# A change to a kernel

A Trainium2 kernel in Tile. Each change is traced through the code before it is run; then its result is given, and at the end why.

## The inputs

From the reference program:

~~~python
kernel_name = 'mk_adj_preln_d2_adj_512_122af1'
def setup_inputs(seed: int = 0):
    np.random.seed(seed)
    _w = jnp.asarray
    def _rec_inputs():
        import jax
        import jax.numpy as jnp
        _gk = jax.random.key(seed)
        x = -0.0002928 + 1 * jax.random.normal(jax.random.fold_in(_gk, 1), (3327, 512), jnp.float32)
        _a = jax.random.bernoulli(jax.random.fold_in(_gk, 2), 0.00480914, (3327, 3327))
        _a = jnp.logical_or(_a, jnp.swapaxes(_a, -1, -2))
        _a = jnp.logical_or(_a, jnp.eye(3327, dtype=bool))
        _af = _a.astype(jnp.float32)
        _af = _af * jax.random.uniform(jax.random.fold_in(_gk, 3), (3327, 3327), jnp.float32, 0.05, 5.41998)
        adj = _af
        return x, adj
    x, adj = _rec_inputs()
    def _L0_gnn_setup():
        import jax, jax.numpy as jnp
        import numpy as np
        N = 8192
        D = 512
        key = jax.random.key(seed)
        ks = jax.random.split(key, 6)
        s = 1.0 / np.sqrt(D)
        return {'x': jax.random.normal(ks[0], (N, D), jnp.float32), 'spatial_encoding': jax.random.normal(ks[1], (N, N), jnp.float32), 'edge_encoding': jax.random.normal(ks[2], (N, N), jnp.float32), 'Wq': jax.random.normal(ks[3], (D, D), jnp.float32) * s, 'bq': jnp.zeros((D,), jnp.float32), 'Wk': jax.random.normal(ks[4], (D, D), jnp.float32) * s, 'bk': jnp.zeros((D,), jnp.float32), 'Wv': jax.random.normal(ks[5], (D, D), jnp.float32) * s, 'bv': jnp.zeros((D,), jnp.float32)}
    _L0_gnn_all = _L0_gnn_setup()
    _L0_gnn_in = {k: v for k, v in _L0_gnn_all.items() if k in ('Wq', 'bq', 'Wk', 'bk', 'Wv', 'bv', )}
    del _L0_gnn_all
    def _L1_gnn_setup():
        import jax, jax.numpy as jnp
        import numpy as np
        N = 4096
        D_IN = 512
        D_OUT = 512
        key = jax.random.key(seed)
        k1, k2, k3 = jax.random.split(key, 3)
        X = jax.random.normal(k1, (N, D_IN), dtype=jnp.float32)
        A = jax.random.uniform(k2, (N, N), dtype=jnp.float32)
        W = jax.random.normal(k3, (D_OUT, D_IN), dtype=jnp.float32) * (1.0 / np.sqrt(D_IN))
        return {'X': X, 'A': A, 'W': W}
    _L1_gnn_all = _L1_gnn_setup()
    _L1_gnn_in = {k: v for k, v in _L1_gnn_all.items() if k in ('W', )}
    del _L1_gnn_all
    return {
        "x": x,
        "adj": adj,
        "L0_gnn_Wq": _L0_gnn_in["Wq"],
        "L0_gnn_bq": _L0_gnn_in["bq"],
        "L0_gnn_Wk": _L0_gnn_in["Wk"],
        "L0_gnn_bk": _L0_gnn_in["bk"],
        "L0_gnn_Wv": _L0_gnn_in["Wv"],
        "L0_gnn_bv": _L0_gnn_in["bv"],
        "L1_gnn_W": _L1_gnn_in["W"],
    }
~~~

## The kernel

This version passes the check below. Parts that the changes do not touch are left out, as marked.

~~~python
import itertools
import math
from contextlib import ExitStack, contextmanager
import concourse.bass as bass
import concourse.tile as tile
from concourse import mybir
from concourse.masks import make_identity
from concourse._compat import with_exitstack
F32 = mybir.dt.float32
AF = mybir.ActivationFunctionType
ALU = mybir.AluOpType
AX = mybir.AxisListType
P = 128
# ... lines 14 to 17 left out
ORDER = ("p5", "p1", "p6", "p7", "p2", "p3", "p4")
B_OF = {"p1": "B11", "p2": "B21", "p3": "B22", "p4": "T4", "p5": "T1", "p6": "T2", "p7": "T3"}
A_OF = {"p1": "A11", "p2": "A12", "p3": "S4", "p4": "A22", "p5": "S1", "p6": "S2", "p7": "S3"}
SUMS = ("S3", "S1", "S2", "S4")
HALF = 13
PAIRS = 6
# ... lines 24 to 44 left out
):
    nc = tc.nc
    NP, D = x.shape
    DC = D // P
    NT = NP // P
    scale = 1.0 / math.sqrt(D)
    E = D // 2
    arena = ctx.enter_context(tc.tile_pool(name="arena", bufs=1))
    banks = ctx.enter_context(tc.tile_pool(name="banks", bufs=1, space=bass.MemoryType.PSUM))
    def large(k, shape, name):
        return arena.tile(shape, F32, name=name, tag=f"large{k}")
    def mid(k, shape, name):
        return arena.tile(shape, F32, name=name, tag=f"mid{k}")
    def half(k, shape, name):
        return arena.tile(shape, F32, name=name, tag=f"half{k}")
    def bank(k, name):
        return banks.tile([P, BW], F32, name=name, tag=f"bank{k}")
    def ring(*slots):
        turn = itertools.cycle(slots)
# ... lines 64 to 68 left out
    def in_order(*engines):
        traced = nc.cur_bb.bb.instructions
        before = traced[-1]
        yield
        begin = next(k for k in reversed(range(len(traced))) if traced[k] is before) + 1
        last = {}
        for ins in traced[begin:]:
            if ins.engine in engines:
                if ins.engine in last:
                    tc.add_manual_dep(ins, last[ins.engine].name,
                                      mybir.DependencyInfo(mybir.DependencyClass.NoSync, mybir.DependencyReason.DATA),
                                      reason="in_order")
                last[ins.engine] = ins
    const = ctx.enter_context(tc.tile_pool(name="const", bufs=1))
    dram = ctx.enter_context(tc.tile_pool(name="dram", bufs=1, space=bass.MemoryType.DRAM))
# ... lines 84 to 105 left out
    rowd = [[dram.tile([P, D], F32, name=f"row{g}_{i}") for i in range(NT)] for g in range(3)]
    normd = {k: [dram.tile([1, 2 * 4 * P], F32, name=f"norm{m}_{k}") for m in range(2)] for k in range(4)}
    t2d = [[dram.tile([P, 4, P], F32, name=f"t2{g}_{t}") for t in range(PAIRS + 1)] for g in range(3)]
    def four_sums(o, g):
        yield nc.vector.tensor_add(o[:, 0:2], g[:, 0:4:3], g[:, 1:2].to_broadcast([P, 2, g.shape[-1]]))
        yield nc.vector.tensor_add(o[:, 2], o[:, 1], g[:, 0])
        yield nc.vector.tensor_add(o[:, 3], o[:, 2], g[:, 2])
    def four_differences(b, first=0):
        if first == 0:
            yield nc.vector.tensor_sub(b[4], b[0], b[1])
        yield nc.vector.tensor_add(b[5], b[3], b[4])
        yield nc.vector.tensor_sub(b[6], b[1], b[3])
        yield nc.vector.tensor_sub(b[7], b[2], b[5])
# ... lines 119 to 121 left out
    def norm(src, kept=None):
        st = small.tile([P, 6], F32, name="st")
        nc.vector.bn_stats(st, src)
        mv = small.tile([P, 2], F32, name="mv") if kept is None else kept
        nc.vector.bn_aggr(mv, st)
        ve = small.tile([P, 1], F32, name="ve")
        nc.vector.tensor_scalar(ve, mv[:, 1:2], EPS, None, op0=ALU.add)
        rstd = small.tile([P, 1], F32, name="rstd") if kept is None else kept[:, 1:2]
        nc.gpsimd.tensor_tensor(rstd, ve, mhalf, op=ALU.pow)
        def bias():
# ... lines 132 to 134 left out
        return rstd, bias
    PACKS = ((0, 4), (4, 3), (7, 3), (10, 3))
    TURN = (1, 2, 0, 3)
    A = {"m1": 0, "p2": 1, "p4": 2, "p5": 3, "p6": 4, "p7": 5, "p3": 6}
    B = {"m1": 0, "p2": 2, "p3": 3, "p5": 4, "p6": 5, "p7": 6, "p4": 7}
    hp = [large(k, [P, 7, 2, n * P], f"hp{k}") for k, (_, n) in enumerate(PACKS)]
    def h_of(t, product, c):
        k = next(k for k, (a, n) in enumerate(PACKS) if a <= t < a + n)
        o = (t - PACKS[k][0]) * P
        return hp[k][:, A[product], c, o : o + P]
    def psum_ring(*ks):
        turn = itertools.cycle(ks)
        return lambda name: bank(next(turn), name)
    x_bank, y_bank, z_bank, tp_bank = psum_ring(0, 1), psum_ring(2, 3), psum_ring(4, 5), psum_ring(6, 7)
    class Chain:
        before = None
        def __init__(self, product, first, more, last):
# ... lines 152 to 154 left out
            product(Z, "p5", True)
            first(3, Z, -1)
            product(X, "p2", True)
            more(0, X)
            product(Y, "p6", False)
            first(1, Y, -1)
            Chain.finish()
            product(Z, "p3", False)
            more(1, Z)
            product(Y, "p7", False)
            more(3, Y)
            def rest():
                product(Y, "p4", False)
                first(2, Y, 1)
                last()
            Chain.before = rest
# ... lines 171 to 186 left out
    for c in range(DC):
# ... lines 188 to 191 left out
        if c > 0:
            for (_, i), queue in zip(order[2 * c - 2 : 2 * c], (nc.sync, nc.scalar)):
# ... lines 194 to 198 left out
    idle = bank(5, "idle")
    for _ in range(8):
        nc.tensor.matmul(idle[:, :P], zero, zero, start=True, stop=True)
    def h_transposed(k, tp_bank=tp_bank):
        a, n = PACKS[k]
        for _, i in (o for o in order if o[0] == k):
            xt = first.pop(i) if i in first else load_x(i)
            rstd, bias = norm(xt)
            ht = n_ring([P, D], "ht")
            nc.scalar.activation(ht, xt, AF.Relu, bias=bias(), scale=rstd)
            nc.sync.dma_start(rowd[0][ROW[i]], ht)
# ... lines 210 to 219 left out
            yield
# ... lines 221 to 226 left out
    class Turned:
        def __init__(self, k):
# ... lines 229 to 231 left out
            for _, i in (o for o in order if o[0] == k):
                xt = load_x(i)
                rstd, bias = norm(xt, stats[:, :, i // HALF * n + i % HALF - a])
                ht = n_ring([P, D], "ht")
                nc.scalar.activation(ht, xt, AF.Relu, bias=bias(), scale=rstd)
                self.row = nc.sync.dma_start(rowd[0][ROW[i]], ht)
            self.stats = stats
        def turn(self):
            k, stats, n = self.k, self.stats, PACKS[self.k][1]
            pt, by_row = tp_bank("tp"), half(3, [P, P], "by_row")
            for m in range(2):
                nc.tensor.transpose(pt[: 2 * n, m * P : (m + 1) * P], stats[:, m], ident)
                rows = by_row[32 * m : 32 * m + 2 * n]
                nc.scalar.copy(rows, pt[: 2 * n, m * P : (m + 1) * P])
                nc.sync.dma_start(normd[k][m][0, : 2 * self.w].rearrange("(i p) -> i p", p=P), rows)
        def load(self):
# ... lines 248 to 250 left out
            for y, blocks in enumerate(((a11, a12), (self.other, a22))):
                c0 = ROW[y * HALF + PACKS[k][0]] * P
                xs = xT[:, c0 : c0 + w].rearrange("(z c p) e -> z p c e", z=2, p=P)
                for z, to in enumerate(blocks):
                    after(nc.sync.dma_start(to, xs[z]), self.row)
            self.norms = []
            for m in range(2):
                self.norms.append(half(m, [P, 2, BW], "norms")[:, :, :w])
                self.loaded = nc.sync.dma_start(
                    self.norms[m], normd[k][m][0:1, : 2 * w].rearrange("a (y e) -> a y e", y=2).to_broadcast([P, 2, w]))
        def parts(self):
            o, (a11, a12, a22, s1, s2, s3, s4) = self.other, (hp[self.k][:, j] for j in range(7))
            mean, by = ([e[:, y : y + 1].to_broadcast([P, 2, self.w]) for y in range(2)] for e in self.norms)
            nc.gpsimd.tensor_sub(a11, a11, mean[0])
            nc.gpsimd.tensor_sub(a12, a12, mean[0])
            def scaled(v, y):
                return nc.vector.scalar_tensor_tensor(v, v, 0.0, by[y], op0=ALU.max, op1=ALU.mult)
            yield nc.vector.tensor_sub(a22, a22, mean[1])
            yield scaled(a22, 1)
            yield nc.vector.tensor_sub(o, o, mean[1])
            yield scaled(o, 1)
            yield nc.vector.tensor_add(s1, a22, o)
            yield scaled(a11, 0)
            yield nc.vector.tensor_add(s2, s1, a11)
            yield scaled(a12, 0)
            yield nc.vector.tensor_add(s4, a12, s2)
            yield nc.vector.tensor_add(s3, a11, o)
    def project_q(k, beside=iter(()), late=0):
# ... lines 279 to 281 left out
        places = itertools.count()
        def place():
            if next(places) >= late:
                next(beside, None)
        def chain(o):
            def product(ps, name, start):
                for c in range(2):
                    nc.tensor.matmul(ps[:, :w], M[B[name]][:, c, o * P : (o + 1) * P], hp[k][:, A[name], c],
                                     start=start and c == 0, stop=c == 1, skip_group_check=True)
            def first(j, ps, sign):
                d = 2 * (j % 2) + o
                nc.scalar.activation(qs[j][:, o, :w], ps[:, :w], AF.Identity, bias=u[:, d : d + 1], scale=float(sign))
                place()
            def more(j, ps):
                nc.vector.tensor_add(qs[j][:, o, :w], qs[j][:, o, :w], ps[:, :w])
                place()
            def last():
# ... lines 299 to 305 left out
            Chain(product, first, more, last)
        for o in range(2):
            chain(o)
    ps = [bank(k, "mm") for k in range(DC)]
    begun = h_transposed(TURN[0], psum_ring(6, 7, 4, 5))
    weighed = half(12, [P, D], "weighed")
    for c in range(DC):
        if c == DC - 1:
            for _ in itertools.islice(begun, 4):
# ... lines 315 to 317 left out
        else:
            nc.vector.scalar_tensor_tensor(weighed, w_k[c // 2][:, c % 2], bq_sb[:, c : c + 1], weighed,
                                           op0=ALU.mult, op1=ALU.add)
# ... lines 321 to 323 left out
    for r in range(DC):
        for z in range(2):
            turned = -scale if r < 2 and z == 0 else scale
            nc.scalar.mul(M[2 * (r // 2) + z][:, r % 2], ps[r][:, z * E : (z + 1) * E], turned)
    nc.vector.scalar_tensor_tensor(M[4], M[0], -1.0, M[1], op0=ALU.mult, op1=ALU.subtract)
# ... lines 329 to 332 left out
    pu = bank(0, "pu")
    for r in range(DC):
        nc.tensor.matmul(pu[:, r : r + 1], weighed[:, r * P : (r + 1) * P], ones, start=True, stop=True)
    nc.vector.tensor_scalar(u, pu[:, :DC], scale, None, op0=ALU.mult)
# ... lines 337 to 344 left out
    with in_order(nc.vector.engine):
        parts = fourth.parts()
        project_q(TURN[2], parts, 4)
        for _ in parts:
# ... lines 349 to 365 left out
    def more_queries(n, qt):
        wd = Q[groups[n][0]]
        qt += [half(k, [P, 2, Q[0]], "qt")[:, :, :wd] for k in q_slots[n % 2][4:]]
        for _ in four_differences(qt):
            yield
        nc.scalar.mul(qt[0], qt[0], -1.0)
        yield
    def adjacency(s, q, t):
        wd, c = Q[s], q * Q[s]
        g = [take([P, 2, Q[0]], f"g{k}")[:, :, :wd] for k, take in enumerate(g_rings)]
# ... lines 376 to 380 left out
    class Pair:
# ... lines 382 to 386 left out
        def to(self, dst):
            return dst[self.s][self.t][:, :, self.c : self.c + self.wd]
        def sum_of_adjacency(self, m):
# ... lines 390 to 393 left out
            parts = ((0, 0), (0, 1)) if m == 0 else ((1, 1), (0, 1))
            nc.vector.tensor_add(o, *(g[k][:, y] for k, y in parts))
            for k, y in parts:
# ... lines 397 to 399 left out
            if m == 1:
                nc.sync.dma_start(self.to(sumd)[:, 0:2], self.o)
        def multiply(self, qt):
            wd, g = self.wd, self.g
            a = [g[0][:, 0], g[0][:, 1], g[1][:, 0], g[1][:, 1]]
            def product(ps, name, start):
                for k in range(2):
                    nc.tensor.matmul(ps[:, :wd], h_of(self.t, name, k), qt[B[name]][:, k], start=start and k == 0,
                                     stop=k == 1, skip_group_check=True)
            def first(n, ps, sign):
                nc.vector.scalar_tensor_tensor(a[n], a[n], 2.0, ps[:, :wd], op0=ALU.mult,
                                               op1=ALU.add if sign > 0 else ALU.subtract)
                if n == 2:
                    nc.scalar.activation(g[1], g[1], AF.Exp, **({"bias": pad} if self.t == HALF - 1 else {}))
                    nc.sync.dma_start(self.to(pd)[:, 0:2], g[1])
# ... lines 415 to 424 left out
        def s1(self):
            s1 = self.g[0][:, 1]
            nc.vector.tensor_add(s1, s1, self.g[1][:, 1])
            nc.sync.dma_start(self.to(pd)[:, 2:4], self.g[0])
        def s2(self):
            nc.vector.tensor_add(self.e[:, 1], self.g[0][:, 0], self.g[0][:, 1])
            nc.sync.dma_start(self.to(pd)[:, 4:6], self.e)
        def s4(self):
            self.last = fours[:, self.t % 2, : self.wd]
            nc.vector.tensor_add(self.last, self.e[:, 1], self.g[1][:, 0])
            nc.sync.dma_start(self.to(pd)[:, 6], self.last)
        def gather(self, m):
            if self.t == 0 and m == 0:
                Pair.acc = acc_ring([P, 2, Q[0]], "acc")[:, :, : self.wd]
            acc, new = Pair.acc, self.last if m else self.g[0][:, 1]
# ... lines 440 to 443 left out
        def total(self, m):
# ... lines 445 to 450 left out
            nc.vector.tensor_reduce(by_32[:, c0 : c0 + self.wd // 32],
                                    Pair.turned[:, m].rearrange("p (j e) -> p j e", e=32), axis=AX.X, op=ALU.add)
    pairs = {}
    fours = mid(12, [P, 2, Q[0]], "s4")
    steps = [(n, t) for n in range(len(groups)) for t in range(HALF)]
    def fetch(k):
        if k < len(steps):
            pairs[k] = Pair(*steps[k])
    def beside_of(k):
        def on(j, what, *args):
            if 0 <= j < len(steps):
                getattr(pairs[j], what)(*args)
        def difference():
            if k < len(steps) and steps[k][1] >= 6:
# ... lines 465 to 482 left out
    with in_order(*(e.engine for e in (nc.vector, nc.tensor, nc.gpsimd, nc.sync))):
        for k, (n, t) in enumerate(steps):
# ... lines 485 to 492 left out
        k = len(steps)
# ... lines 494 to 505 left out
    def place_totals():
        tiled = job_ring([P, P], "tiled")
        for k in range(P // 32):
            nc.vector.tensor_reduce(tiled[:, 32 * k : 32 * k + 32], ident.rearrange("p (a e) -> p e a", e=32), axis=AX.X, op=ALU.add)
        ps = bank(ROLE["p8"], "tot")[:, : 4 * NT]
        nc.tensor.matmul(ps, tiled, by_32, start=True, stop=True)
        ps = ps.rearrange("p (i a) -> p i a", a=4)
        for a in range(4):
            nc.scalar.copy(tot[32 * a : 32 * a + 32, :], ps[32 * a : 32 * a + 32, :, a])
    steps_of_scores = steps
    ROLE = {"p1": 0, "p6": 2, "p7": 4, "p5": 6, "p2": 7, "p3": 1, "p4": 5, "p8": 3}
    def seven():
        return {r: bank(ROLE[r], r) for r in ("p6", "p7", "p5", "p2", "p3", "p4", "p1")}
    verdict = []
    def judge():
        if N < NP:
            other = small.tile([P, 1], F32, name="other")
            nc.vector.tensor_sub(other, tot[:, NT - 2 : NT - 1], tot[:, NT - 1 :])
            nc.vector.scalar_tensor_tensor(tot[:, NT - 1 :], other, padding, tot[:, NT - 1 :], op0=ALU.mult, op1=ALU.add)
# ... lines 525 to 531 left out
        ps = bank(ROLE["p8"], "p8")
# ... lines 533 to 535 left out
        verdict.append(ps)
    def judged():
        ps, one = verdict[0], small.tile([1, 4], F32, name="one")
# ... lines 539 to 555 left out
    def prepare():
        wv_w1.append(weights(wvT))
        bvs.append(half(11, [P, D], "bv_sb"))
# ... lines 559 to 562 left out
    def prepared():
        nc.vector.reciprocal(rs, tot)
        nc.vector.tensor_scalar(dg, dg, 1.0, None, op0=ALU.add)
        nc.gpsimd.tensor_tensor(sd, dg, mh, op=ALU.pow)
        nc.scalar.mul(nsd, sd, -1.0)
    wv_w1 = []
    W, differences = [], []
    def other_weights():
        b11, b21, b22, t1, t2, t3 = blocks((11, 12, 13), "w1")
        b12, t4 = (mid(k, [P, 2, E], "w1") for k in (10, 11))
        W.extend((b11, b12, b21, b22, t1, t2, t3, t4))
# ... lines 574 to 577 left out
        differences.append(four_differences(W))
    def difference():
        next(differences[0])
    def turn_sign():
        nc.scalar.mul(W[0], W[0], -1.0)
    nsd = const.tile([P, NT], F32, name="nsd")
    parts = {}
    def view(k, j):
        if k not in parts:
            n = PACKS[k][1]
            parts[k] = large(k, [P, n, 4, Q[0]], f"part{k}")
        return parts[k][:, j]
    def turns(*views):
        turn = itertools.cycle(views)
# ... lines 592 to 597 left out
    now = [0]
    posted = []
    def post(dst, src):
        posted.append((now[0], lambda: nc.scalar.dma_start(dst, src)))
    def deliver(before):
        while posted and posted[0][0] < before:
            posted.pop(0)[1]()
    def set_up():
# ... lines 606 to 608 left out
            cts[s] = [[free.pop()[:, : H[s]] for d in range(DC)] for y in range(2)]
        cts["to"] = [free.pop() for k in range(2)]
    spare = [(mid, k) for k in range(10, 15)]
    job_ring = ring(*spare[2:], (half, 14))
    x_slots = [lambda k=k: view(2, 1).rearrange("p a w -> p (a w)")[:, k * D : (k + 1) * D] for k in range(3)]
    x_slots = itertools.cycle([*x_slots, lambda: mid(10, [P, D], "xt")])
    h_ring = ring((mid, 11))
    ts_slots = [lambda k=k: view(2, 1).rearrange("p a w -> p (a w)")[:, k * D : (k + 1) * D] for k in range(3)]
    ts_slots = itertools.cycle([*ts_slots, *(lambda k=k: mid(k, [P, D], "ts") for k in range(12, 15))])
    xr_slots = [lambda k=k: view(2, 1).rearrange("p a w -> p (a w)")[:, k * D : (k + 1) * D] for k in range(3)]
    xr_slots = itertools.cycle([*xr_slots, *(lambda f=f, k=k: f(k, [P, D], "xr") for f, k in (*spare[:3], (half, 14)))])
    out_ring = ring(*((half, k) for k in (11, 12, 13)), *spare[3:])
    xr_last = ring(*((half, k) for k in (4, 5, 6)))
    out_last = ring((half, 12), (half, 13), *spare[2:], (half, 14))
    def left(g, s, what, t):
        js = [HALF - 1] if t is None else [t, t + PAIRS]
        a = a_ring().rearrange("p a w -> p (a w)")[:, : len(js) * H[s]].rearrange("p (k w) -> p k w", k=len(js))
        diagonals = []
        for k, j in enumerate(js):
            if g == 0:
                nc.sync.dma_start(a[:, k], pd[s][j][:, E_AT[what], :])
                continue
            if what in SUMS:
                nc.sync.dma_start(a[:, k], sumd[s][j][:, SUMS.index(what), :])
                continue
            y, z = int(what[1]) - 1, int(what[2]) - 1
            r0, c0 = ROW[z * HALF + j] * P, STRIPS[s] * P + y * H[s]
            nc.sync.dma_start(a[:, k], adjT[r0 : r0 + P, c0 : c0 + H[s]])
            d = diagonal(a[:, k], r0, c0)
            if d:
                diagonals.append((a[:, k, d[0]], d[1]))
        return a.rearrange("p k (y w) -> p k y w", y=2), diagonals
    class Right:
        def __init__(self, g, r, t):
            self.g, self.r = g, r
            self.its = (HALF - 1,) if t is None else (t, t + PAIRS)
            self.n = len(self.its)
            self.t2 = t2d[g][PAIRS if t is None else t]
        def rows(self, dst, h, z):
            for k, i in enumerate(self.its):
                src = rowd[self.g][ROW[h * HALF + i]]
                nc.sync.dma_start(dst[:, k], src if z is None else src[:, z * E : (z + 1) * E])
        def load(self):
            n, r = self.n, self.r
            self.b = b_ring([P, 8, P], "b")
            self.own = self.b[:, 0 : 2 * n].rearrange("p (k z) e -> p k (z e)", k=n)
            if r in ("p5", "p6"):
                self.two = r_ring([P, 2, D], "rows")[:, :n]
                self.rows(self.two, 0, None)
            if r in ("p7", "p4"):
                self.one = r_ring([P, 2, E], "rows")[:, :n]
                if r == "p7":
                    self.rows(self.one, 1, 1)
                else:
                    nc.sync.dma_start(self.one, self.t2[:, 0 : 2 * n].rearrange("p (k z) e -> p k (z e)", k=n))
            if r != "p5":
                self.rows(self.own, *{"p1": (0, 0), "p6": (1, 1), "p7": (0, 1), "p2": (1, 0), "p3": (1, 1), "p4": (1, 0)}[r])
        def make(self):
            own, r = self.own, self.r
            if r == "p5":
                yield nc.vector.tensor_sub(own, self.two[:, :, 0:E], self.two[:, :, E:D])
            if r == "p6":
                yield nc.vector.tensor_add(own, own, self.two[:, :, 0:E])
                yield nc.vector.tensor_sub(own, own, self.two[:, :, E:D])
                post(self.t2[:, 0 : 2 * self.n], self.b[:, 0 : 2 * self.n])
            if r in ("p7", "p4"):
                yield nc.vector.tensor_sub(own, own, self.one)
            if self.n == 2:
                yield from four_differences([self.b[:, k] for k in range(8)])
# ... lines 678 to 683 stand in the diff
            for a, d in self.diagonals:
                yield nc.vector.tensor_add(a, a, d)
            if self.t is None:
                return
            self.o = o_ring3()[:, :, : Q[self.s]]
            yield from four_sums(self.o, self.a.rearrange("p k y w -> p (k y) w"))
        def multiply(self, ps):
            a, b, w = self.a, self.right.b, Q[self.s]
# ... lines 692 to 706 stand in the diff
            def region(y, z):
# ... lines 708 to 718 stand in the diff
            nc.scalar.copy(c11, p["p1"])
            nc.vector.tensor_sub(c22, p["p6"], c11)
            nc.vector.tensor_add(c21, c22, p["p7"])
            nc.vector.tensor_sub(c12, c22, p["p5"])
            nc.vector.tensor_sub(c22, c21, p["p5"])
            if self.last:
                for o, c, op in zip(self.parts(self.regions[2]), (c11, c12, c21, c22), (ALU.add, ALU.subtract, ALU.add, ALU.add)):
                    nc.vector.tensor_tensor(o, o, c, op=op)
        def rest(self, ps, names=("p2", "p3", "p4", "p8")):
            p = {k: ps[k][:, : self.width] for k in ("p2", "p3", "p4", "p8")}
            if self.last:
                for o, k in zip(self.parts(self.regions[2]), p):
                    if k in names:
# ... lines 732 to 753 stand in the diff
    class Job:
        def __init__(self, k, s, j):
            self.k, self.s, self.j = k, s, j
        def load(self):
            s, j, w = self.s, self.j, H[self.s]
            self.a, self.b = (job_ring([P, H[0]], "job")[:, :w] for _ in range(2))
            r0, c0 = ROW[self.k * HALF + j] * P, STRIPS[s] * P
            nc.sync.dma_start(self.a, sumd[s][j][:, 1 + self.k])
            nc.sync.dma_start(self.b, adjT[r0 : r0 + P, c0 : c0 + w])
            self.d = diagonal(self.b, r0, c0)
        def make(self):
            nc.vector.tensor_add(self.a, self.a, self.b)
            if self.d:
                nc.vector.tensor_add(self.a[:, self.d[0]], self.a[:, self.d[0]], self.d[1])
            post(sumd[self.s][self.j][:, 2 + self.k], self.a)
    def times_weights(i, w):
        s, y, k = where(i)
        ps = bank(ROLE["p8"], "p8")
        for d in range(DC):
            nc.tensor.matmul(ps, cts[s][y][d][:, k * P : (k + 1) * P], w[d], start=d == 0, stop=d == DC - 1)
        return ps
    xts = {}
    def attend_load(i):
        xts[i] = next(x_slots)()
        nc.scalar.dma_start(xts[i], x[i * P : (i + 1) * P])
    def attend(i):
        xt, ps = xts[i], times_weights(i, wv_w1[0])
        nc.vector.scalar_tensor_tensor(xt, ps, rs[:, i : i + 1], xt, op0=ALU.mult, op1=ALU.add)
        nc.vector.tensor_add(xt, xt, bvs[0])
# ... lines 783 to 791 stand in the diff
    AFTER = ((0, 0), (0, 2), (0, 4), (0, 6), (1, 1), (1, 3), (1, 5))
    class Temp:
        def __init__(self, *its):
            self.its = its
        def blocks(self):
            return [[cts[s][y][2 * z + c][:, k * P : (k + 1) * P] for c in range(2)]
                    for s, y, k in map(where, self.its) for z in range(2)]
        def sums(self):
            a11, a12, a21, a22 = self.blocks()
            self.o = half(14, [P, 4, 2, P], "rows")
            for k, x, y in ((1, a21, a22), (2, None, a11), (3, None, a12), (0, a11, a21)):
                for c in range(2):
                    yield nc.vector.tensor_add(self.o[:, k, c], self.o[:, {2: 1, 3: 2}[k], c] if x is None else x[c], y[c])
        def product(self, j):
            name, h, new, n, sign = PARTS[j]
            if j == 0:
                self.ps = bank(ROLE["p8"], "pw").rearrange("p (k e) -> p k e", k=2)
                self.to = [next(ts_slots)() for _ in self.its]
            left, ps = {"m1": 0, "p2": 1, "p4": 3}.get(name), self.ps[:, h]
            for c in range(2):
                a = self.o[:, {"p7": 0, "p5": 1, "p6": 2, "p3": 3}[name], c] if left is None else self.blocks()[left][c]
                nc.tensor.matmul(ps, a, W[B[name]][:, c], start=new and c == 0, stop=c == 1, skip_group_check=True)
            i = self.its[n // 2]
            to, by = self.to[n // 2][:, n % 2 * E : (n % 2 + 1) * E], (sd if sign > 0 else nsd)[:, i : i + 1]
            if name in ("p2", "p5", "p6", "p4"):
                nc.scalar.mul(to, ps, by)
            else:
                nc.vector.scalar_tensor_tensor(to, ps, by, to, op0=ALU.mult, op1=ALU.add)
            if j == len(PARTS) - 1:
                for i, ts in zip(self.its, self.to):
                    post(rowd[2][i], ts)
    xrs = {}
    def finish_load(i, z=(0, 1)):
        c0, c1 = z[0] * E, (z[-1] + 1) * E
        xrs[i] = next(xr_slots)()
        nc.scalar.dma_start(xrs[i][:, c0:c1], x1d[i][:, c0:c1])
    def last_load(i):
        xr = xr_last([P, 2, E], "xr")
        for k in range(2):
            xrs[i + k] = xr[:, k]
            nc.scalar.dma_start(xr[:, k], x1d[i + k][:, 0:E])
    def turned(i, z, spot):
        s, y, k = where(i)
        pt = bank(spot, "pt")
        for d in range(z[0] * DC // 2, (z[-1] + 1) * DC // 2):
            nc.tensor.transpose(pt[:, d * P : (d + 1) * P], cts[s][y][d][:, k * P : (k + 1) * P], ident)
        return pt
    turned_last = {}
    def turn_last(i):
        turned_last[i] = turned(i, (0,), LAST[i - 20])
    LAST = tuple(ROLE[p] for p in ("p6", "p7", "p5", "p2", "p3", "p1"))
    def finish(i, z=(0, 1), spot=None, queue=nc.scalar):
        c0, c1 = z[0] * E, (z[-1] + 1) * E
        xr = xrs[i]
        pt = turned(i, z, ROLE["p8"]) if spot is None else turned_last[i]
        o = (out_ring if spot is None else out_last)([P, D], "r")
        nc.scalar.activation(o[:, c0:c1], pt[:, c0:c1], AF.Relu, scale=sd[:, i : i + 1])
        nc.vector.tensor_add(o[:, c0:c1], o[:, c0:c1], xr[:, c0:c1])
        posted.append((now[0], lambda: queue.dma_start(out[i * P : (i + 1) * P, c0:c1], o[:, c0:c1])))
    every = (*range(PAIRS), None)
    rights = {(g, r, t): Right(g, r, t) for g in range(3) for r in ORDER for t in every}
    steps = [Step(g, r, s, t, rights[g, r, t]) for g in range(3) for r in ORDER for s in range(2) for t in every]
    between = {}
    def number_of(g, r, s, t):
        return ((g * len(ORDER) + r) * 2 + s) * len(every) + t
    def at(k, what, *args):
        between.setdefault(k, []).append((what, args))
    early = []
    for g in range(3):
        for n, r in enumerate(ORDER):
            for t, e in enumerate(every):
                k = number_of(g, n, 0, t)
                rh = rights[g, r, e]
                for what, when in ((rh.load, k - 5), (rh.make, k - 3)):
                    if when < 0:
                        early.append(what)
# ... lines 868 to 871 left out
    for n, job in enumerate(jobs):
# ... lines 873 to 875 left out
    def rows(g, k, i, *z):
        if g == 0:
            at(k - 2, attend_load, i)
            at(k, attend, i)
            at(k + 1, attended, i)
        else:
            at(k - 2, finish_load, i, *z)
            at(k, finish, i, *z)
    k = number_of(0, 5, 1, 2)
    for i in ROW:
        if steps[k].t is None:
            k += 1
        rows(0, k, i)
        k += 1
    inserted, sums_of = {}, {}
    k = number_of(1, 5, 1, 2)
    for n in range(0, NT, 2):
        if steps[k].t is None:
            k += 1
        w = Temp(*ROW[n : n + 2])
        sums_of[k] = w.sums
        for j, (later, m) in enumerate(AFTER):
            inserted.setdefault((k + later, m), []).append((w, j))
        k += 2
    within = {}
    for (n, s, t), its in {
        (5, 1, 1): (0,), (5, 1, 2): (1,), (5, 1, 3): (2,), (5, 1, 4): (3,), (5, 1, 5): (4,),
        (6, 0, 1): (5,), (6, 0, 2): (6, 14), (6, 0, 3): (15, 16), (6, 0, 4): (17, 18),
        (6, 1, 1): (19, 7), (6, 1, 2): (8, 9), (6, 1, 3): (10, 11), (6, 1, 4): (12, 13),
    }.items():
        for i, when in zip(its, (between, within)):
            if i is not None:
                k = number_of(2, n, s, t)
                at(k - 2, finish_load, i)
                when.setdefault(k, []).append((finish, (i,)))
    for t, i in enumerate(range(20, NT)):
        rows(2, number_of(2, 4, 0, t + 2), i, (1,))
    for n, i in enumerate(range(20, NT, 2)):
        at(number_of(2, 6, 1, 2) + n, last_load, i)
    for k, what in ((1, totals), (3, place_totals), (2, prepare), (6, prepared), (8, judge), (9, judged)):
        at(k, what)
    k = number_of(1, 4, 0, 0)
    at(k, other_weights)
    for n in range(4):
        at(k + 3 + n, difference)
    at(k + 8, turn_sign)
    for k in range(3):
        steps[k].load()
    for what in early:
        for _ in what() or ():
            pass
    for k in range(2):
        for _ in steps[k].sums():
            pass
    banks_of, gathers = {}, {}
    resting = []
    waiting = []
    def flow(tasks):
        for what, args in tasks:
            yield from what(*args) or (None,)
    def first_of(parts):
        while parts:
            for _ in parts[0]:
                yield
            parts.pop(0)
    def do(part, n=None):
        for _ in itertools.islice(part, n):
            pass
    def run(k):
        step, now[0] = steps[k], k
        if k + 3 < len(steps):
            steps[k + 3].load()
        if step.t == 0:
# ... lines 949 to 962 stand in the diff
            do(sums_of.pop(k)())
        for j, _ in enumerate(itertools.chain((None,), step.multiply(banks_of))):
            for w, n in inserted.get((k, j), ()):
                w.product(n)
            if j == 4 and t == PAIRS - 1 and gatherer.last:
                gatherer.first(banks_of)
            for what, args in within.get(k, ()) if j == 4 else ():
                what(*args)
            if j == 2 and k in sums_of:
                sums = sums_of.pop(k)()
                do(sums, 4)
                waiting.insert(1, sums)
            elif weighs and j > 0:
# ... lines 976 to 981 stand in the diff
                for n, names in enumerate((("p2", "p3"), ("p4", "p8"))):
                    gatherer.rest(banks_of, names)
# ... lines 984 to 998 stand in the diff
        elif resting:
            waiting.append(resting.pop(0))
            added += 1
        waiting.append(flow([(what, args) for what, args in between.get(k, ()) if "load" not in what.__name__]))
        if (k + 1, 0) not in inserted and (k + 1, 1) not in inserted:
            do(first_of(waiting))
        while len(waiting) > added:
            do(waiting.pop(0))
    with in_order(*(e.engine for e in (nc.vector, nc.tensor, nc.gpsimd, nc.scalar, nc.sync))):
        for k in range(len(steps)):
            run(k)
        deliver(len(steps))
        now[0] = len(steps)
        for n, i in enumerate(range(20, NT)):
            finish(i, (0,), LAST[n], nc.scalar if n % 2 else nc.sync)
        deliver(len(steps) + 1)
    return flags[0]
@with_exitstack
def general_kernel(
    ctx: ExitStack,
    tc: tile.TileContext,
    x: bass.AP,
    adj: bass.AP,
    adjT: bass.AP,
    wq: bass.AP,
    wk: bass.AP,
    wvT: bass.AP,
    bq: bass.AP,
    bv: bass.AP,
    w1T: bass.AP,
    out: bass.AP,
):
    nc = tc.nc
    N, D = x.shape
    DC = D // P
    NT = (N + P - 1) // P
    NB = (N + BW - 1) // BW
    TB = BW // P
    scale = 1.0 / math.sqrt(D)
    def rows(i):
        return min(P, N - i * P)
    def width(b):
        return min(BW, N - b * BW)
    def tiles_of(b):
        return range(b * TB, min(NT, (b + 1) * TB))
    def pieces(n):
        m = n - n % 16
        return [(0, m), (m, n)] if m and m < n else [(0, n)]
    def load(dst, src, n):
        for a, z in pieces(n):
            nc.sync.dma_start(dst[a:z], src[a:z])
    def store(dst, src, n):
        for a, z in pieces(n):
            nc.sync.dma_start(dst[a:z], src[a:z])
    const = ctx.enter_context(tc.tile_pool(name="const", bufs=1))
    held = ctx.enter_context(tc.tile_pool(name="held", bufs=1))
    work = ctx.enter_context(tc.tile_pool(name="work", bufs=2))
    psum = ctx.enter_context(tc.tile_pool(name="psum", bufs=2, space=bass.MemoryType.PSUM))
    dram = ctx.enter_context(tc.tile_pool(name="dram", bufs=1, space=bass.MemoryType.DRAM))
    ident = const.tile([P, P], F32, name="ident")
    make_identity(nc, ident)
    mhalf = const.tile([P, 1], F32, name="mhalf")
    nc.vector.memset(mhalf, -0.5)
    bq_sb = const.tile([P, DC], F32, name="bq_sb")
    nc.sync.dma_start(bq_sb, bq)
    qh = [held.tile([P, DC, TB * P if b < NB - 1 else len(tiles_of(b)) * P], F32, name=f"qh{b}")
          for b in range(NB)]
    def h1(i):
        b, t = divmod(i, TB)
        return qh[b][: rows(i), :, t * P : (t + 1) * P]
    x1d = [dram.tile([rows(i), D], F32, name=f"x1d{i}") for i in range(NT)]
    def layernorm(dst, src, n):
# ... lines 1071 to 1075 left out
        nc.vector.tensor_scalar(ve[:n], mv[:n, 1:2], EPS, None, op0=ALU.add)
        rstd = work.tile([P, 1], F32, name="rstd")
        nc.gpsimd.tensor_tensor(rstd[:n], ve[:n], mhalf[:n], op=ALU.pow)
        nc.vector.tensor_scalar(dst, src, mv[:n, 0:1], rstd[:n], op0=ALU.subtract, op1=ALU.mult)
    with tc.tile_pool(name="kv", bufs=1) as kv:
        hT = [kv.tile([P, DC, width(b)], F32, name=f"hT{b}") for b in range(NB)]
        v = [kv.tile([P, D], F32, name=f"v{i}") for i in range(NT)]
        with tc.tile_pool(name="proj", bufs=1) as proj:
            def load_x(i):
                xt = proj.tile([P, D], F32, name="xt", bufs=4)
                load(xt, x[i * P : i * P + rows(i)], rows(i))
# ... lines 1087 to 1111 left out
            def h_transposed(b):
                for i in tiles_of(b):
                    n, t = rows(i), i % TB
# ... lines 1115 to 1119 left out
                    nc.scalar.activation(hT[b][:, :, t * P : t * P + n], pt[:, :, :n], AF.Relu)
            def project(b):
                wd = width(b)
                for o in range(DC):
# ... lines 1124 to 1127 left out
                    nc.vector.tensor_scalar(qh[b][:, o, :wd], ps[:, :wd], u[:, o : o + 1], scale / 2,
                                            op0=ALU.add, op1=ALU.mult)
                for i in tiles_of(b):
                    n, t = rows(i), i % TB
# ... lines 1132 to 1146 left out
        def scores(i):
            n = rows(i)
# ... lines 1149 to 1151 left out
            for c in range(NB):
                wd = width(c)
                s = sp.tile([P, BW], F32, name="s")
                load(s[:n, :wd], adj[i * P : i * P + n, c * BW : c * BW + wd], n)
                ch.append(s)
            xt = work.tile([P, D], F32, name="xr")
            load(xt[:n], x[i * P : i * P + n], n)
            for c in range(NB):
                wd = width(c)
# ... lines 1161 to 1164 left out
                nc.vector.tensor_tensor_reduce(ch[c][:n, :wd], ch[c][:n, :wd], ps[:n, :wd], 2.0, LOWEST,
                                               op0=ALU.add, op1=ALU.max, accum_out=mx[:n, c : c + 1])
# ... lines 1167 to 1169 left out
            for c in range(NB):
                wd = width(c)
                nc.scalar.activation(ch[c][:n, :wd], ch[c][:n, :wd], AF.Exp, bias=nmx[:n],
# ... lines 1173 to 1178 left out
        def transposed(i, c):
            n = rows(i)
            pt = psum.tile([P, TB, P], F32, name="tp")
            sb = work.tile([P, TB, P], F32, name="pT", bufs=3)
            full = width(c) // P
            for k, j in enumerate(tiles_of(c)):
                m = rows(j)
# ... lines 1186 to 1188 left out
            if full < len(tiles_of(c)):
                m = width(c) - full * P
                cp(sb[:m, full, :n], pt[:m, full, :n])
            return sb
        def attend(i):
            n = rows(i)
# ... lines 1195 to 1197 left out
            for c in range(NB):
                now = sb
                if c + 1 < NB:
                    sb = transposed(i, c + 1)
                for k, j in enumerate(tiles_of(c)):
                    m = rows(j)
                    nc.tensor.matmul(ps[:n], now[:m, k, :n], v[j][:m], start=j == 0, stop=j == NT - 1)
            nc.vector.scalar_tensor_tensor(xt[:n], ps[:n], rs[:n], xt[:n], op0=ALU.mult, op1=ALU.add)
# ... lines 1206 to 1208 left out
            nc.scalar.activation(h1(i), y[:n].rearrange("p (c e) -> p c e", c=DC), AF.Relu)
# ... lines 1210 to 1216 left out
    with tc.tile_pool(name="conv", bufs=1) as conv:
# ... lines 1218 to 1222 left out
        def chunk(j, b, diagonal):
            m, wd = rows(j), width(b)
# ... lines 1225 to 1236 left out
        def temp(b, axt):
            for i in tiles_of(b):
                n, t = rows(i), i % TB
# ... lines 1240 to 1244 left out
        waiting = None
        for b in range(NB):
            wd = width(b)
            acc = [psum.tile([P, BW], F32, name="mm", bufs=4) for _ in range(DC)]
            for j in range(NT):
                m = rows(j)
                a = chunk(j, b, True)
                for d in range(DC):
                    nc.tensor.matmul(acc[d][:, :wd], h1(j)[:, d, :], a[:m, :wd],
# ... lines 1254 to 1261 left out
        for b in range(NB):
# ... lines 1263 to 1265 left out
            for i in its:
                xr = conv.tile([P, D], F32, name="x1", bufs=8)
                load(xr, x1d[i], rows(i))
                res.append(xr)
            for j in range(NT):
                m = rows(j)
                a = chunk(j, b, False)
                for t, i in enumerate(its):
                    n = rows(i)
# ... lines 1275 to 1279 left out
            for t, i in enumerate(its):
                n = rows(i)
                r = conv.tile([P, D], F32, name="r", bufs=4)
                nc.scalar.activation(r[:n], acc[t][:n], AF.Relu, scale=sd[i][:n])
                nc.vector.tensor_add(r[:n], r[:n], res[t][:n])
                store(out[i * P : i * P + n], r[:n], n)
def kernel(x, adj, L0_gnn_Wq, L0_gnn_bq, L0_gnn_Wk, L0_gnn_bk, L0_gnn_Wv, L0_gnn_bv, L1_gnn_W):
# ... lines 1287 to 1315 left out
    for name, a in ins.items():
        arrays[f"in_{name}_dram"] = a
        args.append(nc.dram_tensor(f"in_{name}_dram", a.shape, mybir.dt.from_np(a.dtype), kind="ExternalInput").ap())
    out = nc.dram_tensor("out_dram", ins["x"].shape, F32, kind="ExternalOutput").ap()
    with tile.TileContext(nc) as tc:
        with tc.tile_pool(name="flag", bufs=1) as flag:
            bad = flag.tile([1, 1], mybir.dt.int32, name="bad")
            x_in, xT_in, adj_in, *rest = args
            n = x.shape[0]
            with tc.If(graph_layers_kernel(tc, x_in, xT_in, *rest, out, bad, n) > 0):
                general_kernel(tc, x_in[:n], adj_in, *rest, out[:n])
    r = run_bass_kernel_spmd(nc, [arrays], core_ids=[0])
    return r.results[0]["out_dram"][:n]
~~~

## The check

Each version is built for the chip and then run in the instruction-level simulator with its race detector on. The run must end, and the outputs must be finite and agree with the reference within bounds. A version can fail by a data race, a semaphore race, a deadlock, NaN or inf, wrong values, a read of memory that it has not written, or a refusal by the build. The simulator fills memory that was never written with NaN and refuses most reads of bytes that still belong to an earlier tile. Tile gives a tile its slot at its first write; tiles of one tag take their slots in the order in which the code first writes them, while other ready work may be reordered; a deadlock over slots is found when the kernel is built.

## Change 1, to the kernel above

~~~diff
--- before.py
+++ after.py
@@ -678,6 +678,7 @@
     class Step:
         def __init__(self, g, r, s, t, right):
             self.g, self.r, self.s, self.t, self.right = g, r, s, t, right
+            self.seeded = seeded(r, s) and (g, r, s) != (2, ORDER[-1], 1)
         def load(self):
             self.a, self.diagonals = left(self.g, self.s, A_OF[self.r], self.t)
         def sums(self):
@@ -692,15 +693,20 @@
             if self.t is None:
                 for k, (y, z) in enumerate(((0, 0), (0, 1), (1, 0), (1, 1))):
                     yield nc.tensor.matmul(ps[("p2", "p3", "p4", "p8")[k]][:, :w], b[:, z], a[:, 0, y],
-                                           start=k == 3, stop=True)
+                                           start=k == 3 and not self.seeded, stop=True, skip_group_check=True)
                 return
             o, first = self.o, [("p1", 0, a[:, 0, 0])]
             seven = [("p6", 5, o[:, 2]), ("p7", 6, o[:, 0]), ("p5", 4, o[:, 1]),
                      ("p2", 2, a[:, 1, 0]), ("p3", 3, o[:, 3]), ("p4", 7, a[:, 1, 1])]
             for r, i, m in seven + first if self.t == 0 else first + seven:
-                yield nc.tensor.matmul(ps[r][:, :w], b[:, i], m, start=self.t == 0,
-                                       stop=self.t == PAIRS - 1 and r in ("p1", "p5", "p6", "p7"))
+                adds = r in ("p2", "p3", "p4") and self.seeded
+                yield nc.tensor.matmul(ps[r][:, :w], b[:, i], m, start=self.t == 0 and not adds,
+                                       stop=self.t == PAIRS - 1 and r in ("p1", "p5", "p6", "p7"), skip_group_check=True)
     flags = []
+    SEEDED = {"p6": (0, -1.0), "p7": (1, 1.0), "p2": (0, 1.0), "p3": (1, 1.0), "p4": (2, 1.0)}
+    def seeded(r, s):
+        return r in SEEDED and (r, s) != ("p6", 0)
+    INTO = {"p6": 1, "p7": 2, "p2": 0, "p3": 1, "p4": 2}
     class Gather:
         def __init__(self, r, s, last):
             ct, hw, qw = cts[s], H[s], Q[s]
@@ -708,11 +714,17 @@
                 return [ct[y][2 * z + k] for k in range(2)]
             self.r, self.last, self.place = r, last, {"p5": (1, 1), "p1": (0, 0)}.get(r)
             self.to = region(*self.place) if self.place else [cts["to"][k][:, :hw] for k in range(2)]
-            self.width = qw
+            self.width, self.seeded = qw, seeded(r, s) and not last
             self.spots = ((0, slice(0, qw)), (1, slice(0, qw)), (0, slice(qw, hw)), (1, slice(qw, hw)))
             self.regions = [region(y, z) for y in range(2) for z in range(2)]
         def parts(self, of):
             return [of[k][:, w] for k, w in self.spots]
+        def seed(self, ps, names):
+            if self.seeded:
+                j, sign = SEEDED[self.r]
+                for k, c in zip(("p2", "p3", "p4", "p8"), self.parts(self.regions[j])):
+                    if k in names:
+                        nc.scalar.mul(ps[k][:, : self.width], c, sign)
         def first(self, ps):
             p = {k: ps[k][:, : self.width] for k in ("p1", "p6", "p7", "p5")}
             c11, c12, c21, c22 = self.parts(self.to)
@@ -732,22 +744,18 @@
                         nc.vector.tensor_add(o, o, p[k])
                 return
             c11, c12, c21, c22 = self.parts(self.to)
-            nc.vector.tensor_add(c11, c11, p["p2"])
-            nc.vector.tensor_sub(c12, p["p3"], c12)
-            nc.vector.tensor_add(c21, c21, p["p4"])
-            nc.vector.tensor_add(c22, c22, p["p8"])
+            o11, o12, o21, o22 = self.parts(self.regions[INTO[self.r]]) if self.r in INTO else (c11, c12, c21, c22)
+            for k, o, c in zip(p, (o11, o12, o21, o22), (c11, c12, c21, c22)):
+                if k in names:
+                    nc.vector.tensor_tensor(o, p[k], c, op=ALU.subtract if k == "p3" else ALU.add)
         def settle(self):
             r11, r12, r21, r22 = self.regions
-            for k, to in enumerate(self.to):
-                if self.r == "p6":
-                    yield nc.vector.tensor_sub(r12[k], to, r11[k])
-                elif self.r == "p7":
-                    yield nc.vector.tensor_add(r21[k], to, r12[k])
+            for k in range(2):
+                if self.r == "p6" and not self.seeded:
+                    yield nc.vector.tensor_sub(r12[k], r12[k], r11[k])
+                if self.r == "p7":
                     yield nc.vector.tensor_sub(r12[k], r22[k], r12[k])
                     yield nc.vector.tensor_sub(r22[k], r21[k], r22[k])
-                elif not self.place and not self.last:
-                    t = {"p2": r11, "p3": r12, "p4": r21}[self.r]
-                    yield nc.vector.tensor_add(t[k], t[k], to)
     def where(i):
         s = int(i >= STRIPS[1])
         return (s, *divmod(i - STRIPS[s], HT[s]))
@@ -783,9 +791,12 @@
         post(x1d[i], xt)
         normed[i] = norm(xt)
     def attended(i):
-        h1 = h_ring([P, D], "h1")
-        nc.scalar.activation(h1, xts[i], AF.Relu, bias=normed[i][1](), scale=normed[i][0])
-        nc.scalar.dma_start(rowd[1][i], h1)
+        bias = normed[i][1]()
+        def rows():
+            h1 = h_ring([P, D], "h1")
+            nc.scalar.activation(h1, xts[i], AF.Relu, bias=bias, scale=normed[i][0])
+            nc.scalar.dma_start(rowd[1][i], h1)
+        rows()
     normed = {}
     PARTS = (("p2", 1, True, 0, 1), ("m1", 0, True, 0, -1), ("p5", 1, False, 3, -1), ("p6", 0, False, 1, -1),
              ("p3", 1, False, 1, 1), ("p7", 0, False, 3, 1), ("p4", 0, False, 2, 1))
@@ -949,14 +960,13 @@
             banks_of.update(seven())
         if not cts:
             set_up()
-        if step.t is None:
-            banks_of["p8"] = bank(ROLE["p1"], "p8")
         t = step.t
         for what, args in between.get(k, ()):
             if "load" in what.__name__:
                 what(*args)
-        if t == PAIRS - 1:
-            gathers[step.r, step.s] = Gather(step.r, step.s, k == len(steps) - 2)
+        if t == 0:
+            gathers[step.r, step.s] = Gather(step.r, step.s, k == len(steps) - len(every))
+            gathers[step.r, step.s].seed(banks_of, ("p2", "p3", "p4"))
         gatherer = gathers.get((step.r, step.s))
         weighs = any((k, j) in inserted for j in range(7))
         if k in sums_of and not waiting:
@@ -976,6 +986,8 @@
                 do(first_of(waiting), 2)
         deliver(k)
         if t is None:
+            if not gatherer.last:
+                gatherer.rest(banks_of, ("p2", "p3", "p4"))
             do(first_of(waiting))
             if gatherer.last:
                 flags.append(nc.values_load(bad, min_val=0, max_val=1))
@@ -984,15 +996,18 @@
                     for i in range(20 + 3 * n, 23 + 3 * n):
                         turn_last(i)
             else:
-                gatherer.rest(banks_of)
+                gatherer.rest(banks_of, ("p8",))
         added = 2 + (t is None)
         waiting.append(steps[k + 2].sums() if k + 2 < len(steps) else iter(()))
         if t == PAIRS - 1 and not gatherer.last:
             do(first_of(waiting))
             gatherer.first(banks_of)
+        if t == PAIRS - 1:
+            banks_of["p8"] = bank(ROLE["p1"], "p8")
+            gatherer.seed(banks_of, ("p8",))
         if t is None and gatherer.r == "p7":
             settle = gatherer.settle()
-            resting.extend((itertools.islice(settle, 3), settle))
+            resting.extend((itertools.islice(settle, 2), settle))
             added -= 1
         elif t is None:
             waiting.append(gatherer.settle())
~~~

### Trace

1. The hunks, in order.
- H1, `Step.__init__`: new flag `self.seeded`.
- H2, `multiply`: `start` is dropped on the p2, p3, p4 and p8 banks when seeded, and `skip_group_check=True` is added. New `SEEDED`, `seeded`, `INTO`.
- H3, `Gather`: new flag `seeded`; new `seed` writes PSUM with `nc.scalar.mul` from `cts` regions.
- H4, `rest`, `settle`: results go to `regions[INTO[r]]`; `settle` is shortened.
- H5, `attended`: the same three calls inside a closure.
- H6, `run`: the p8 bank leaves the top; `Gather` is built at `t == 0` and seeds three banks.
- H7: `rest` is split into (p2, p3, p4) and (p8).
- H8: `bank0` is taken as p8 at `t == 5` and seeded; `islice(settle, 2)`.

2. Names and flags. `seeded` is defined after the class but before `steps = [Step(...)]` runs, so it resolves. There are 3·7·2·7 = 294 steps. `len(steps) - len(every)` = 287 is (2, p4, 1, t=0), the same block the old 292 marked. For that block both flags are False: the Step flag by the tuple test, the Gather flag by `not last`. Elsewhere both equal `seeded(r, s)`, so they agree. In H5 only `bias()` moves ahead of the `h1` tile call, which changes no data.

3. What a seeded matmul does. ScalarE writes `ps[k][:, :qw]`, then the `t == 0` matmul runs with `start=False`. The Trainium skill, page "PSUM — Partial Sum Buffer", states that ScalarE writes leave the written-bits alone. A matmul without the first flag adds where the bit is set and overwrites where it is clear. It warns that only a zero seed is safe either way. So each seed survives only if the last TensorE writers of that bank left columns 0..qw set on all quadrants.

4. Banks 7, 1, 5 (p2, p3, p4) and 0 (p8, shared with p1). A `start` matmul clears the whole bank and sets only its own columns `:w`, with `w = Q[s]`. The outputs cover 128 partitions. With `HALF = 13` and 26 row tiles, two strips of two halves give HT 7 and 6. That gives H = 896 and 768, Q = 448 and 384. Lines 24 to 44 are left out, but `[P, 2, Q[0]]` sliced by `:wd` and `[P, H[0]]` sliced by `:w` show strip 0 as the wider. The range 20..25 handled last in one half agrees with HT[1] = 6.

5. Banks 7, 1, 5 block by block, for one g.
- (p5,0), (p5,1), (p1,0), (p1,1): unseeded, `start` at t=0.
- (p6,0): excluded by `(r, s) != ("p6", 0)`, so `start` clears the bank and sets columns 0..447.
- (p6,1): seeded, width 384, bits set, adds.
- (p7,0) through (p4,1): no `start` on these banks, so 0..447 stay set.

Had (p6,0) been seeded, columns 384..447 would be clear after (p1,1); the exclusion closes that. Other users: `times_weights`, `Temp.product`, `finish` and `judge` use `ROLE["p8"]` = bank 3. `turn_last` touches these banks only in the last block. No other clear intervenes.

6. Bank 0. In each block p1 runs `start=self.t == 0 and not adds` with `adds` False, which clears bank 0 and sets 0..w-1 for the same s. At t=5 `first` reads it through `nc.scalar.copy(c11, p["p1"])`. Then the new tile of tag `bank0` is seeded over the same width, and the `t is None` matmul adds with bits set. The seed is the tile's first write and waits on the release of p1, whose reader is traced earlier, so no cycle forms. For unseeded blocks the first write stays the `start=True` matmul. In the last block `first` ran at j == 4, before the new tile.

7. Algebra, with P the product of a block and R the regions. Old `rest` built `to` = P from (c11+p2, p3−c12, c21+p4, c22+p8). The new `tensor_tensor(o, p[k], c)` gives p+c, and p3−c12 for p3. Seeds enter with plus sign in all four parts, since p is always the first operand.
- p5: R22 = P5. p1: R11 = P1. Neither is in `INTO`, so in place as before.
- p6 seeded: seed −R11, into R12, giving P6 − R11, the old `r12 = to − r11`. For (p6,0): R12 = P6, then `settle` subtracts R11.
- p7: seed +R12, into R21, giving P7 + R12, the old first line. The other two lines are kept.
- p2 into R11, p3 into R12, p4 into R21, each seeded with itself: the old `t += to`.

The indices match.

8. Are seeds read after the region is final? The risky case is a deferred `settle`. `cts[s]` is per strip, and blocks alternate s, so a seed for (r, s) comes 8 steps after the None step of the previous (r', s).
- (p6,0) settle is appended at its None step k; `do(first_of(waiting))` drains it by step k+1. The seed of (p7,0) is at k+8.
- p7 settle: four yields, split 2 and 2 in `resting`. One piece is appended per following step through `elif resting`, so it is done within about 3 steps. The line above that `elif` is in the diff context and handles only `t is None`. R12 is next seeded by p3, 22 steps on. p2 seeds R11, which p7 does not touch.
- p7's p8 seed reads R12 part 3 at t=5, before its own settle rewrites R12.
- p2: the p8 seed reads R11 part 3 at t=5, and `rest` writes it at None.

All reads see final values.

9. Is the early `rest` ordered? At `t is None` the `multiply` loop has traced all four matmuls before `rest(("p2","p3","p4"))`. `first` ran at step t=5. The shared `cts["to"]` is consumed at the None step, before the next block's `first`. Jobs that read `cts` from `number_of(g, 5, 1, 2)` need p3 of strip 0, written now at its None step, no later than before. R11, R12, R21 still become final at the same blocks.

10. Never-written bytes. Seeds read R11 after p1, R12 after p6, R21 after p7, all written in the same g. R12 under p6 and R21 under p7 are outputs only in `rest`. Seeded PSUM tiles are written over exactly the columns the matmuls add to.

11. Legality and neighbours. `nc.scalar.mul` writes fp32 to PSUM from SBUF, a 4-byte write the same page allows. Each `tensor_tensor` has one PSUM input. ScalarE seed, TensorE write and VectorE read meet on one bank only through tile dependencies, which Tile tracks. At t=0 `seven()` makes new tiles; the seeds wait on the previous block's `rest`, traced earlier on VectorE. The manual edges of `in_order` follow trace order and add no cycle. `deliver` DMAs on the scalar queue depend only on earlier traced work. `stop=True` mid-chain has no effect on bits, and group checks are skipped on every matmul here. No new SBUF tile appears.

12. Weighing. No certain fault was found. The riskiest new access is the `start=False` matmul onto a ScalarE seed in banks 7, 1, 5 at width 448. It is closed by `(r, s) != ("p6", 0)`, which leaves a `start` matmul of the wide strip ahead of every seeded block. The residual doubts are the left-out strip widths and the build's view of a seeded group. The forecast is a pass.

Verdict before the run: it passes the check (chance of passing: 77 in 100).

### Result

The version passed the check.

## Why change 1 passed

A near version deadlocked:

~~~text
DeadlockException: Deadlock detected!
Tile xt_5874 (needed by I-5875, InstDMACopy from kernel.py::786) is waiting for a slot of tag 'mid10' of pool 'arena' (bufs=1); all of that tag's slots are held by xt_5729.
Tile job_6004 (needed by I-6006, InstDMACopy from kernel.py::769) is waiting for a slot of tag 'mid13' of pool 'arena' (bufs=1); all of that tag's slots are held by job_5758.
If the tiles on a line above must be live at the same time, raise bufs= for their tag or give some of them another tag.
  line 1335, in kernel: with tile.TileContext(nc) as tc:
~~~

From that version to this one:

~~~diff
--- before.py
+++ after.py
@@ -797,5 +797,5 @@
             nc.scalar.activation(h1, xts[i], AF.Relu, bias=bias, scale=normed[i][0])
             nc.scalar.dma_start(rowd[1][i], h1)
-        posted.append((now[0], rows))
+        rows()
     normed = {}
     PARTS = (("p2", 1, True, 0, 1), ("m1", 0, True, 0, -1), ("p5", 1, False, 3, -1), ("p6", 0, False, 1, -1),
~~~

The closest break was the last line of `attended`. The near version queued the closure with `posted.append((now[0], rows))`, so the ScalarE activation that reads `xts[i]` was traced only at `deliver` of a later step. One of the four `x_slots` is `mid(10, [P, D], "xt")` in `arena` with `bufs=1`. For a row attended at step k, `attended` runs at k+1 at the earliest, and the posted closure runs at `deliver(k)` of step k+2 or later. The row four later loads at its own `k - 2`, also step k+2 where no `t is None` step is skipped between the two rows (the twelfth and sixteenth rows, both on `mid10`, are such a pair), and loads are issued at the top of `run`, before `deliver`. Its `nc.scalar.dma_start` needs the slot while the last reader of the earlier tile stands behind it on ScalarE, and `in_order` chains ScalarE in trace order. That matches the message: xt_5874 waits for `mid10`, held by xt_5729. The `mid13` line is likely a consequence. The build found the cycle, so no program resulted. Calling `rows()` at once traces the reader ahead of that load. The rule comes from the code and the message: a slot is freed only after its last reader.

The seeds hold by the written-bits rule of the Trainium skill, page "PSUM — Partial Sum Buffer": `(r, s) != ("p6", 0)` leaves a `start` matmul of the wide strip ahead of the seeded blocks. The chip was not run.

The trace in hindsight. Steps 5 and 6 settled the PSUM seeds, but the trace missed the slot risk: step 2 closed `attended` on data alone and never compared the last reader of `xts[i]` with the reload of `mid10`. Step 5 is false for one block: (2, p4, 1) is unseeded and does run `start` on banks 7, 1, 5, which is harmless since no seeded block follows it. The counts of step 8 stand: None of (p6,0) is k, (p6,1) takes k+1 to k+7, so the seed of (p7,0) is at k+8, and "22 steps on" is 8+14. In step 11, "group checks are skipped on every matmul here" holds for the two matmul calls of `Step.multiply`; `times_weights` and `place_totals` lack the flag but write bank 3, which is never seeded. Step 4 rested on left-out strip widths. The pass settles the widths' order and the build's acceptance of seeded groups.

To carry over. When a change moves or defers the last reader of a tile in a one-slot tag, find the step at which the next tile of that tag is first written, and, where the reader and that write stand on the same engine held in trace order, check that the reader is traced before that write.
